# A change to a kernel

A Trainium2 kernel in Tile for eight cores. Each change is traced through the code before it is run; then its result is given, and at the end why.

## The inputs

From the reference program:

~~~python
kernel_name = 'mk_cond_seq_d2_seqx_r2_e56039'
~~~

The reference program's inputs, by name, type and shape, before any split over the cores:

~~~text
x: bfloat16 [8, 1024, 512]
cond_1024: bfloat16 [8, 512]
L0_cond_Wqkv: bfloat16 [512, 1536]
L0_cond_bqkv: bfloat16 [1536]
L0_cond_Wproj: bfloat16 [512, 512]
L0_cond_bproj: bfloat16 [512]
L0_cond_W1: bfloat16 [512, 2048]
L0_cond_b1: bfloat16 [2048]
L0_cond_W2: bfloat16 [2048, 512]
L0_cond_b2: bfloat16 [512]
L0_cond_Wt: bfloat16 [512, 3072]
L0_cond_bt: bfloat16 [3072]
L0_cond_g1: bfloat16 [512]
L0_cond_be1: bfloat16 [512]
L0_cond_g2: bfloat16 [512]
L0_cond_be2: bfloat16 [512]
L1_cond_w_proj: bfloat16 [1024, 512]
L1_cond_b_proj: bfloat16 [1024]
L1_cond_rms_weight: bfloat16 [512]
~~~

## The kernel

This version passes the check below.

~~~python
from collections import deque
import concourse.bass as bass
from concourse import mybir
from concourse.masks import make_identity
BF = mybir.dt.bfloat16
F32 = mybir.dt.float32
ALU = mybir.AluOpType
ACT = mybir.ActivationFunctionType
AX = mybir.AxisListType
CHUNKS = [(0, 256), (256, 256), (512, 256), (768, 128), (896, 128)]
MAGIC = 12582912.0
EPS_Q = 1e-5
def input_shard_spec():
    return {
        "x": (("core_a", "core_b", "hbm"), None, None),
        "cond_1024": (("core_a", "core_b", "hbm"), None),
    }
def kernel(tc, ins, outs):
    nc = tc.nc
    out = outs[0]
    g = lambda n: ins["L0_cond_" + n]
    l1 = lambda n: ins["L1_cond_" + n]
    x_d = ins["x"][0]
    c_d = ins["cond_1024"]
    PE, SC, DV = mybir.EngineType.PE, mybir.EngineType.Activation, mybir.EngineType.DVE
    from contextlib import ExitStack
    es = ExitStack()
    with es:
        P = es.enter_context(tc.sbuf_pool(name="const", bufs=1))
        w2b = es.enter_context(tc.sbuf_pool(name="work2", bufs=2))
        w1b = es.enter_context(tc.sbuf_pool(name="work1", bufs=1))
        sm = es.enter_context(tc.sbuf_pool(name="small", bufs=4))
        U = es.enter_context(tc.sbuf_pool(name="union", bufs=1))
        KB = 1024
        O_WT, O_WQKV, O_HT, O_XB, O_XN, O_WPJ, O_WL = 0, 24 * KB, 36 * KB, 44 * KB, 52 * KB, 56 * KB, 60 * KB
        O_WQ = 68 * KB
        O_PT = 70 * KB
        def pt_tile():
            return U.tile([128, 2, 512], BF, name="pt", tag="pt", bufs=10, offset=O_PT)
        ps_s = es.enter_context(tc.psum_pool(name="ps_s", bufs=3))
        ps_o = es.enter_context(tc.psum_pool(name="ps_o", bufs=1))
        ps_d = es.enter_context(tc.psum_pool(name="ps_d", bufs=1))
        def stile():
            return ps_s.tile([128, 2, 512], F32, name="s", tag="s")
        rowc = P.tile([4, 128], BF, name="rowc")
        rows = P.tile([44, 128], BF, name="rows")
        rows2 = P.tile([36, 128], BF, name="rows2")
        R = {}
        def ld_rows(eng, tile_, base, name, ap, off, n):
            eng.dma_start(
                out=tile_[off : off + n, :], in_=ap.rearrange("(a p) -> a p", p=128)
            )
            R[name] = base + off
        xb = U.tile([128, 8, 512], BF, name="xb", offset=O_XB)
        x_t = x_d.rearrange("(t p) f -> p t f", p=128)
        wt = U.tile([128, 4, 3072], BF, name="wt", offset=O_WT)
        wt_t = g("Wt").rearrange("(k p) n -> p k n", p=128)
        wqkv = U.tile([128, 4, 1536], BF, name="wqkv", offset=O_WQKV)
        wqkv_t = g("Wqkv").rearrange("(k p) n -> p k n", p=128)
        nc.sync.dma_start(out=xb[:, 0:2, :], in_=x_t[:, 0:2, :])
        ld_rows(nc.scalar, rowc, 0, "c", c_d[0], 0, 4)
        ld_rows(nc.sync, rows, 4, "bt", g("bt"), 0, 24)
        nc.sync.dma_start(out=xb[:, 2:4, :], in_=x_t[:, 2:4, :])
        ld_rows(nc.sync, rows, 4, "g1", g("g1"), 24, 4)
        ld_rows(nc.sync, rows, 4, "be1", g("be1"), 28, 4)
        nc.sync.dma_start(out=wt[:, :, 0:1024], in_=wt_t[:, :, 0:1024])
        ld_rows(nc.sync, rows, 4, "bqkv", g("bqkv"), 32, 12)
        nc.sync.dma_start(out=wqkv[:, :, 0:1024], in_=wqkv_t[:, :, 0:1024])
        nc.sync.dma_start(out=xb[:, 4:6, :], in_=x_t[:, 4:6, :])
        nc.sync.dma_start(out=xb[:, 6:8, :], in_=x_t[:, 6:8, :])
        nc.sync.dma_start(out=wqkv[:, :, 1024:1536], in_=wqkv_t[:, :, 1024:1536])
        ld_rows(nc.sync, rows2, 48, "g2", g("g2"), 0, 4)
        ld_rows(nc.sync, rows2, 48, "be2", g("be2"), 4, 4)
        ld_rows(nc.sync, rows2, 48, "b1", g("b1"), 8, 16)
        ld_rows(nc.sync, rows2, 48, "bp1", l1("b_proj"), 24, 8)
        ld_rows(nc.sync, rows2, 48, "rmsw", l1("rms_weight"), 32, 4)
        nc.sync.dma_start(out=wt[:, :, 1024:2048], in_=wt_t[:, :, 1024:2048])
        nc.sync.dma_start(out=wt[:, :, 2048:3072], in_=wt_t[:, :, 2048:3072])
        wpj = U.tile([128, 4, 512], BF, name="wpj", offset=O_WPJ)
        nc.sync.dma_start(out=wpj[:], in_=g("Wproj").rearrange("(k p) n -> p k n", p=128))
        bcs = P.tile([128, 5, 512], BF, name="bcs")
        for i, ap in enumerate(
            [g("bt")[1024:1536], g("bt")[2560:3072], g("bproj"), g("b2"), c_d[0]]
        ):
            nc.sync.dma_start(out=bcs[:, i, :], in_=ap[0:512].partition_broadcast(128))
        wl = U.tile([128, 8, 512], BF, name="wl", offset=O_WL)
        nc.sync.dma_start(out=wl[:], in_=l1("w_proj").rearrange("(a p) n -> p a n", p=128))
        w1 = P.tile([128, 4, 2048], BF, name="w1")
        nc.sync.dma_start(out=w1[:], in_=g("W1").rearrange("(k p) n -> p k n", p=128))
        w2 = P.tile([128, 16, 512], BF, name="w2")
        nc.sync.dma_start(out=w2[:], in_=g("W2").rearrange("(k p) n -> p k n", p=128))
        idb = P.tile([128, 128], BF, name="idb")
        make_identity(nc, idb[:])
        idf = P.tile([128, 128], F32, name="idf")
        mhalf = P.tile([128, 8], F32, name="mhalf")
        nc.vector.memset(mhalf[:], -0.5)
        onesf = P.tile([128, 128], F32, name="onesf")
        nc.vector.memset(onesf[:], 1.0)
        vaug = P.tile([128, 8, 16, 33], BF, name="vaug")
        nc.vector.memset(vaug[:, :, :, 32:33], 1.0)
        with tc.manual_schedule(engines={PE, SC, DV}):
            cols = P.tile([128, 48], F32, name="cols")
            cols2 = P.tile([128, 36], F32, name="cols2")
            warm = U.tile([128, 512], BF, name="warm", offset=O_WQ)
            nc.vector.memset(warm[:], 0.0)
            wps_ = stile()
            def warmup(n):
                for _ in range(n):
                    nc.tensor.matmul(wps_[:, 0, :], warm[:, 0:128], warm[:], start=True, stop=True)
            mv0 = sm.tile([128, 4, 2], F32, name="mv0")
            def bn0(t):
                st = sm.tile([128, 6], F32, name="st", tag="st")
                nc.vector.bn_stats(st[:], xb[:, t, :])
                nc.vector.bn_aggr(mv0[:, t, :], st[:])
            warmup(6)
            bn0(0)
            tps = stile()
            rps = tps[:, 0, :].bitcast(BF)
            nc.tensor.transpose(rps[:, 0:4], rowc[:, :], idb[0:4, 0:4])
            nc.vector.tensor_copy(cols[:, 0:4], rps[:, 0:4])
            warmup(4)
            bn0(1)
            def col(n, i=0, m=1):
                r = R[n] + i
                return cols[:, r : r + m] if r < 48 else cols2[:, r - 48 : r - 48 + m]
            th = sm.tile([128, 4], F32, name="th")
            nc.scalar.activation(th[:], col("c", 0, 4), ACT.Tanh, scale=0.5)
            sc1 = sm.tile([128, 4], F32, name="sc1")
            nc.vector.tensor_scalar(sc1[:], th[:], 0.5, 0.5, op0=ALU.mult, op1=ALU.add)
            sc = P.tile([128, 4], BF, name="sc")
            nc.vector.tensor_tensor(sc[:], sc1[:], col("c", 0, 4), op=ALU.mult)
            scb = U.tile([128, 4, 128], BF, name="scb", offset=O_WQ + KB)
            bn0(2)
            bn0(3)
            nc.tensor.transpose(rps[:, 4:48], rows[:, :], idb[0:44, 0:44])
            warmup(6)
            def tp_cols(ps, js):
                for n, j in enumerate(js):
                    for k in range(4):
                        nc.tensor.matmul(
                            ps[:, n : n + 1],
                            wt[:, k, j * 128 : (j + 1) * 128],
                            sc[:, k : k + 1],
                            start=(k == 0),
                            stop=(k == 3),
                        )
            def mod_pre(j0, nm):
                if nm in bt1s:
                    return bt1s[nm]
                bt1 = P.tile([128, 4], F32, name="bt1" + nm)
                nc.vector.tensor_scalar(bt1[:], col("bt", j0 + 4, 4), 1.0, None, op0=ALU.add)
                bt1s[nm] = bt1
                return bt1
            bt1s = {}
            def mod_coef(ps, j0, gn, bn, nm):
                bt1 = mod_pre(j0, nm)
                s1 = sm.tile([128, 4], F32, name="s1" + nm)
                nc.vector.tensor_tensor(s1[:], ps[:, 4:8], bt1[:], op=ALU.add)
                sh = sm.tile([128, 4], F32, name="sh" + nm)
                nc.vector.tensor_tensor(sh[:], ps[:, 0:4], col("bt", j0, 4), op=ALU.add)
                a = P.tile([128, 4], F32, name="a" + nm)
                nc.vector.tensor_tensor(a[:], s1[:], col(gn, 0, 4), op=ALU.mult)
                b = P.tile([128, 4], F32, name="b" + nm)
                nc.vector.tensor_tensor(b[:], s1[:], col(bn, 0, 4), op=ALU.mult)
                nc.vector.tensor_tensor(b[:], b[:], sh[:], op=ALU.add)
                return a, b
            tp1 = stile()[:, 0, :]
            tp_cols(tp1, range(0, 8))
            tail_mode = [False]
            def ln_stats(srcs, nm):
                n = len(srcs)
                mv = sm.tile([128, 4, 2], F32, name="mv" + nm, tag="mv")
                for i, s in enumerate(srcs):
                    st = sm.tile([128, 6], F32, name="st", tag="st")
                    nc.vector.bn_stats(st[:], s)
                    nc.vector.bn_aggr(mv[:, i, :], st[:])
                ve = sm.tile([128, 4], F32, name="ve" + nm, tag="ve")
                nc.vector.tensor_scalar(ve[:, 0:n], mv[:, 0:n, 1], 1e-5, None, op0=ALU.add)
                rs = sm.tile([128, 4], F32, name="rs" + nm, tag="rs")
                nc.gpsimd.tensor_tensor(rs[:, 0:n], ve[:, 0:n], mhalf[:, 0:n], op=ALU.pow)
                return mv, rs
            hT = U.tile([128, 4, 1024], BF, name="hT", offset=O_HT)
            qT = [P.tile([128, 1024], BF, name=f"qT{j}") for j in range(4)]
            kT = [P.tile([128, 1024], BF, name=f"kT{j}") for j in range(4)]
            xns = {}
            def ln1_norm(G, pr):
                if pr == 0:
                    xns[G] = U.tile([128, 4, 512], BF, name=f"xn{G}", offset=O_XN)
                xn = xns[G]
                ts = [4 * G + 2 * pr, 4 * G + 2 * pr + 1]
                if G == 0:
                    mv, rs = mv0, rs0
                else:
                    mv, rs = ln_stats([xb[:, t, :] for t in ts], f"g{G}{pr}")
                o = 2 * pr if G == 0 else 0
                for i, t in enumerate(ts):
                    nc.vector.tensor_scalar(
                        xn[:, 2 * pr + i, :], xb[:, t, :], mv[:, o + i, 0:1], rs[:, o + i : o + i + 1],
                        op0=ALU.subtract, op1=ALU.mult,
                    )
            def ln1_tr2(G):
                xn = xns[G]
                pb = stile()[:].rearrange("p a b -> p (a b)").bitcast(BF)
                for k in range(4):
                    for i in range(4):
                        nc.tensor.transpose(
                            pb[:, k * 512 + i * 128 : k * 512 + (i + 1) * 128],
                            xn[:, i, k * 128 : (k + 1) * 128], idb[:],
                        )
                for k in range(4):
                    nc.vector.tensor_scalar(
                        hT[:, k, G * 512 : (G + 1) * 512], pb[:, k * 512 : (k + 1) * 512],
                        a1[:, k : k + 1], b1m[:, k : k + 1], op0=ALU.mult, op1=ALU.add,
                    )
            def ln1_tr(G):
                xn = xns[G]
                for kp in range(2):
                    s = stile()
                    for kk in range(2):
                        pb = s[:, kk, :].bitcast(BF)
                        for i in range(4):
                            nc.tensor.transpose(
                                pb[:, i * 128 : (i + 1) * 128],
                                xn[:, i, (kp * 2 + kk) * 128 : (kp * 2 + kk + 1) * 128], idb[:],
                            )
                    for kk in range(2):
                        k = kp * 2 + kk
                        pb = s[:, kk, :].bitcast(BF)
                        dst = hT[:, k, G * 512 : (G + 1) * 512]
                        if kk == 0:
                            nc.vector.tensor_scalar(
                                dst, pb[:, 0:512], a1[:, k : k + 1], b1m[:, k : k + 1],
                                op0=ALU.mult, op1=ALU.add,
                            )
                        else:
                            nc.scalar.activation(
                                dst, pb[:, 0:512], ACT.Identity,
                                bias=b1m[:, k : k + 1], scale=a1[:, k : k + 1],
                            )
            def dps():
                return ps_d.tile([128, 512], F32, name="d", tag="d")
            def qk_mm(ps, ft, G):
                for k in range(4):
                    nc.tensor.matmul(
                        ps, wqkv[:, k, ft * 128 : (ft + 1) * 128],
                        hT[:, k, G * 512 : (G + 1) * 512], start=(k == 0), stop=(k == 3),
                    )
            def qk_ev(dst, ps, ft, G, act=False):
                if act:
                    nc.scalar.activation(
                        dst[:, G * 512 : (G + 1) * 512], ps, ACT.Identity, bias=col("bqkv", ft)
                    )
                else:
                    nc.vector.tensor_scalar(
                        dst[:, G * 512 : (G + 1) * 512], ps, col("bqkv", ft), None, op0=ALU.add
                    )
            def qk_proj(dst, ft, G):
                ps = dps()[:]
                qk_mm(ps, ft, G)
                qk_ev(dst, ps, ft, G)
            def qk_pair(j, G, act=False):
                s = stile()
                qk_mm(s[:, 0, :], 4 + j, G)
                qk_mm(s[:, 1, :], j, G)
                qk_ev(kT[j], s[:, 0, :], 4 + j, G)
                qk_ev(qT[j], s[:, 1, :], j, G, act)
            def v_mm(ps, t):
                for k in range(4):
                    nc.tensor.matmul(
                        ps, hT[:, k, t * 128 : (t + 1) * 128], wqkv[:, k, 1024:1536],
                        start=(k == 0), stop=(k == 3),
                    )
            def v_ev(ps, t):
                nc.vector.tensor_copy(
                    vaug[:, t, :, 0:32], ps.rearrange("p (h d) -> p h d", d=32)
                )
            def v_proj(t):
                ps = dps()[:]
                v_mm(ps, t)
                v_ev(ps, t)
            def v_pair(t):
                s = stile()
                for i in range(2):
                    v_mm(s[:, i, :], t + i)
                for i in range(2):
                    v_ev(s[:, i, :], t + i)
            ve0 = sm.tile([128, 4], F32, name="ve0")
            nc.vector.tensor_scalar(ve0[:], mv0[:, :, 1], 1e-5, None, op0=ALU.add)
            rs0 = sm.tile([128, 4], F32, name="rs0")
            nc.gpsimd.tensor_tensor(rs0[:], ve0[:], mhalf[:, 0:4], op=ALU.pow)
            nc.vector.tensor_copy(cols[:, 4:48], rps[:, 4:48])
            mod_pre(0, "m1")
            nc.vector.tensor_copy(idf[:], idb[:])
            ln1_norm(0, 0)
            ln1_norm(0, 1)
            a1, b1m = mod_coef(tp1, 0, "g1", "be1", "m1")
            ln1_tr(0)
            qk_pair(0, 0, act=True)
            nc.vector.tensor_copy(scb[:], sc[:].unsqueeze(2).to_broadcast([128, 4, 128]))
            ln1_norm(1, 0)
            ln1_norm(1, 1)
        with tc.manual_schedule(engines={PE, SC}):
            xr = P.tile([128, 8, 512], F32, name="xr")
            rw = P.tile([128, 2, 512], F32, name="rw")
            wrow, srow = (rw[:, i, :] for i in range(2))
            gb = P.tile([128, 2, 512], BF, name="gb")
            gate1, gate2 = (gb[:, i, :] for i in range(2))
            r1 = P.tile([128, 2, 512], BF, name="r1")
            wps = P.tile([128, 4, 512], BF, name="wps")
            b1c = P.tile([128, 16], F32, name="b1c")
            w2s = w2
            a2b = {}
            def f_rows2():
                ps = dps()
                pb = ps[:].bitcast(BF)
                nc.tensor.transpose(pb[:, 0:36], rows2[0:36, :], idb[0:36, 0:36])
                nc.vector.tensor_copy(cols2[:], pb[:, 0:36])
            def f_mod2():
                ps = dps()
                tp_cols(ps, range(12, 20))
                a2, b2 = mod_coef(ps, 12, "g2", "be2", "m2")
                b2b = P.tile([128, 4], BF, name="b2b")
                nc.vector.tensor_copy(b2b[:], b2[:])
                a2b["a2"], a2b["b2b"] = a2, b2b
            def f_w1bias():
                ps = dps()
                for f in range(16):
                    for k in range(4):
                        nc.tensor.matmul(
                            ps[:, f : f + 1], w1[:, k, f * 128 : (f + 1) * 128],
                            a2b["b2b"][:, k : k + 1], start=(k == 0), stop=(k == 3),
                        )
                nc.vector.tensor_tensor(b1c[:], ps[:, 0:16], col("b1", 0, 16), op=ALU.add)
                for k in range(4):
                    nc.vector.tensor_scalar(
                        w1[:, k, :], w1[:, k, :], a2b["a2"][:, k : k + 1], None, op0=ALU.mult
                    )
            def f_gate(dst, c0, bi):
                def f():
                    ps = dps()
                    for k in range(4):
                        nc.tensor.matmul(
                            ps[:], scb[:, k, :], wt[:, k, c0 : c0 + 512],
                            start=(k == 0), stop=(k == 3),
                        )
                    nc.vector.tensor_tensor(dst, ps[:], bcs[:, bi, :], op=ALU.add)
                return f
            bvb = P.tile([128, 4, 128], BF, name="bvb")
            def f_bv():
                nc.vector.tensor_copy(
                    bvb[:], col("bqkv", 8, 4).unsqueeze(2).to_broadcast([128, 4, 128])
                )
                ps = dps()
                for k in range(4):
                    nc.tensor.matmul(
                        ps[:], bvb[:, k, :], wpj[:, k, :], start=(k == 0), stop=(k == 3)
                    )
                rt = w2b.tile([128, 512], BF, name="rt", tag="wq2")
                nc.vector.tensor_tensor(rt[:], ps[:], bcs[:, 2, :], op=ALU.add)
                nc.vector.tensor_tensor(r1[:, 0, :], rt[:], gate1, op=ALU.mult)
                for t in range(8):
                    f_xr(t)
                for k in range(4):
                    nc.vector.tensor_tensor(wps[:, k, :], wpj[:, k, :], gate1, op=ALU.mult)
                nc.gpsimd.tensor_tensor(r1[:, 1, :], bcs[:, 3, :], gate2, op=ALU.mult)
            def f_xr(t):
                nc.gpsimd.tensor_tensor(xr[:, t, :], xb[:, t, :], r1[:, 0, :], op=ALU.add)
            def f_w2s(k0):
                nc.vector.tensor_tensor(
                    w2s[:, k0 : k0 + 2, :], w2[:, k0 : k0 + 2, :],
                    gate2.unsqueeze(1).to_broadcast([128, 2, 512]), op=ALU.mult,
                )
            def f_w2p(k):
                nc.gpsimd.tensor_tensor(w2s[:, k, :], w2[:, k, :], gate2, op=ALU.mult)
            def f_l1_a():
                cb = bcs[:, 4, :]
                am = sm.tile([128, 1], F32, name="am")
                nc.vector.tensor_reduce(
                    am[:], cb, axis=AX.X, op=ALU.max, apply_absolute_value=True
                )
                nc.vector.tensor_scalar(am[:], am[:], EPS_Q, None, op0=ALU.max)
                ivs = P.tile([128, 1], F32, name="ivs")
                nc.vector.tensor_scalar(ivs[:], am[:], 1.0 / 127.0, None, op0=ALU.mult)
                scl = P.tile([128, 1], F32, name="scl")
                nc.vector.reciprocal(scl[:], am[:])
                nc.vector.tensor_scalar(scl[:], scl[:], 127.0, None, op0=ALU.mult)
                cf = w1b.tile([128, 512], F32, name="cf", tag="cbt")
                nc.vector.tensor_scalar(cf[:], cb, scl[:], MAGIC, op0=ALU.mult, op1=ALU.add)
                nc.vector.tensor_scalar(
                    cf[:], cf[:], MAGIC + 127.0, MAGIC - 128.0, op0=ALU.min, op1=ALU.max
                )
                cq = U.tile([128, 512], BF, name="cq", offset=O_WQ)
                nc.vector.tensor_scalar(cq[:], cf[:], -MAGIC, None, op0=ALU.add)
                rsum = P.tile([128, 8], F32, name="rsum")
                a2b["cq"], a2b["rsum"], a2b["ivs"] = cq, rsum, ivs
            def f_l1_s(a):
                nc.vector.tensor_reduce(
                    a2b["rsum"][:, a : a + 1], wl[:, a, :], axis=AX.X, op=ALU.add,
                    apply_absolute_value=True,
                )
            def f_l1_b():
                rs1 = sm.tile([128, 1], F32, name="rs1")
                nc.vector.tensor_reduce(rs1[:], a2b["rsum"][:], axis=AX.X, op=ALU.add)
                ps = dps()
                nc.tensor.matmul(ps[:, 0:1], onesf[:], rs1[:], start=True, stop=True)
                mean = P.tile([128, 1], F32, name="mean")
                nc.vector.tensor_scalar(
                    mean[:], ps[:, 0:1], 1.0 / (1024 * 512), EPS_Q, op0=ALU.mult, op1=ALU.max
                )
                hi = P.tile([128, 2], F32, name="hi")
                nc.vector.tensor_scalar(hi[:, 0:1], mean[:], 0.5, None, op0=ALU.mult)
                nc.vector.tensor_scalar(hi[:, 1:2], mean[:], -0.5, None, op0=ALU.mult)
                emb = P.tile([128, 2, 8], F32, name="emb2")
                a2b["emb2"], a2b["mean"], a2b["hi"] = emb, mean, hi
            def f_l1_q(a, i):
                t3 = w2b.tile([128, 512], BF, name="wq3", tag="wq3")
                nc.vector.scalar_tensor_tensor(
                    t3[:], wl[:, a, :], a2b["hi"][:, i : i + 1], a2b["cq"][:],
                    op0=ALU.is_lt if i else ALU.is_gt, op1=ALU.mult,
                    accum_out=a2b["emb2"][:, i, a : a + 1],
                )
            def f_l1_c():
                emb = P.tile([128, 8], F32, name="emb")
                a2b["emb"] = emb
                e2 = a2b["emb2"]
                nc.vector.tensor_tensor(emb[:], e2[:, 0, :], e2[:, 1, :], op=ALU.subtract)
                nc.vector.tensor_scalar(
                    emb[:], emb[:], a2b["mean"][:], a2b["ivs"][:], op0=ALU.mult, op1=ALU.mult
                )
                nc.vector.tensor_tensor(emb[:], emb[:], col("bp1", 0, 8), op=ALU.add)
                wc = P.tile([128, 4], F32, name="wc")
                nc.vector.tensor_scalar(wc[:], emb[:, 0:4], 1.0, None, op0=ALU.add)
                nc.vector.tensor_tensor(wc[:], wc[:], col("rmsw", 0, 4), op=ALU.mult)
                a2b["wc"] = wc
            def f_l1_d(which):
                src = a2b["wc"][:, 0:4] if which == 0 else a2b["emb"][:, 4:8]
                cbt = w1b.tile([128, 4, 128], F32, name="cbt", tag="cbt")
                nc.vector.tensor_copy(cbt[:], src.unsqueeze(2).to_broadcast([128, 4, 128]))
                ps = dps()
                for k in range(4):
                    nc.tensor.matmul(
                        ps[:, k * 128 : (k + 1) * 128], cbt[:, k, :], idf[:],
                        start=True, stop=True,
                    )
                nc.vector.tensor_copy(wrow if which == 0 else srow, ps[:])
            chains = []
            def qt_pair(j):
                s = stile()
                for i in range(2):
                    qk_mm(s[:, i, :], j + i, 1)
                for i in range(2):
                    qk_ev(qT[j + i], s[:, i, :], j + i, 1)
            pre = {
                0: lambda: v_pair(0),
                1: lambda: qk_pair(1, 0),
                2: lambda: ln1_tr2(1),
                3: lambda: v_pair(4),
                4: lambda: v_pair(6),
                5: lambda: qk_pair(2, 0),
                6: lambda: qk_pair(3, 0),
            }
            def l1_fin():
                f_l1_c()
                f_l1_d(0)
            at = {
                0: lambda: v_proj(2),
                1: lambda: v_proj(3),
                2: lambda: qk_proj(kT[0], 4, 1),
                3: lambda: qk_proj(kT[1], 5, 1),
                4: f_rows2,
                5: lambda: qk_proj(kT[2], 6, 1),
                6: lambda: qk_proj(kT[3], 7, 1),
                7: f_mod2,
                8: f_gate(gate1, 1024, 0),
                9: f_gate(gate2, 2560, 1),
                10: f_bv,
                11: f_w1bias,
                12: lambda: qk_proj(qT[0], 0, 1),
                13: lambda: qk_proj(qT[1], 1, 1),
                14: f_l1_b,
                15: lambda: qk_proj(qT[2], 2, 1),
                16: lambda: qk_proj(qT[3], 3, 1),
            }
            side = deque()
            side.append((4, f_l1_a))
            for a in range(8):
                side.append((5, lambda a=a: f_l1_s(a)))
            for k0 in range(0, 8, 2):
                side.append((12, lambda k0=k0: f_w2s(k0)))
            for a in range(8):
                for i in range(2):
                    side.append((15, lambda a=a, i=i: f_l1_q(a, i)))
            side.append((15, f_l1_c))
            poolq = deque(range(8, 16))
            cond2 = deque([lambda: f_l1_d(0), lambda: f_l1_d(1)])
            def run_need(p):
                if p in pre:
                    pre.pop(p)()
            def take_side(p):
                if side and p >= side[0][0]:
                    side.popleft()[1]()
            def slot(p):
                if p >= 11 and poolq:
                    f_w2p(poolq.popleft())
                if p in at:
                    at.pop(p)()
                    take_side(p)
                    return
                if p > 15 and not side and cond2:
                    cond2.popleft()()
                    return
                for ch in sorted(eligible(), key=lambda c: c["q"][0][0] not in ("ot", "proj", "h2")):
                    q = ch["q"]
                    if p >= mlp_from and q[0][0] != "burst" and p >= q[0][1] + ch["p"]:
                        q.popleft()[2]()
                        ch["p"] = p
                        take_side(p)
                        return
                for _ in range(3):
                    take_side(p)
            def eligible():
                r = []
                for i, ch in enumerate(chains):
                    if ch["q"] and (ch["small"] or not any(c["q"] for c in chains[:i])):
                        r.append(ch)
                return r
            def burst_chain(p):
                for ch in eligible():
                    if ch["q"][0][0] == "burst" and p >= ch["p"] + ch["q"][0][1] and p > w2_ready:
                        return ch
                return None
            def l1_done():
                while side:
                    side.popleft()[1]()
                while cond2:
                    cond2.popleft()()
            mlp_from, w2_ready = 18, 19
            ev_tiles = {}
            tail_cc = []
            def ev_tile(tk):
                return U.tile(
                    [128, 8, 512], BF, name=f"every_{tk}",
                    offset=O_PT + (tk - 6) * 8 * KB if tk >= 6 else O_WT + (tk % 2) * 8 * KB,
                )
            def send(cc, recv, dst, src):
                inc = cc.remote_dma_broadcast_einops(
                    dst[:], src[:], remote_sem=recv, repeat="R p f -> S p R f"
                )
                cc.wait_inc(recv, inc, acquire=[dst[:]])
            def bcast(dst, src):
                if tail_cc:
                    send(tail_cc[0], tail_cc.pop(1), dst, src)
                    return
                with tc.collective(
                    replica_groups=[list(range(8))], shared_outs=[dst[:]], sems=1
                ) as cc:
                    send(cc, cc.sems[0], dst, src)
            def mlp_chunk(ci, p0, last):
                q0, Q = CHUNKS[ci]
                nq = Q // 128
                on = on_tiles[ci]
                t0 = q0 // 128
                st = {"u": 0}
                small = Q == 128
                nsm = ci - (len(CHUNKS) - 2)
                x1 = U.tile(
                    [128, nq, 512], F32, name=f"x1_{ci}",
                    offset=O_HT + ((4 + 2 * nsm) * KB if small else 0),
                )
                o_x1b = (6, 4)[nsm] if small else (ci % 2) * 6
                x1b = U.tile([128, nq, 512], F32, name=f"x1b_{ci}", offset=O_XB + o_x1b * KB)
                onT = U.tile(
                    [128, 4, Q], BF, name=f"onT_{ci}", offset=O_WPJ + ((2 + nsm) * KB if small else 0)
                )
                if small:
                    o_s = (O_XN + 2 * KB, O_WT + 20 * KB)[nsm]
                    xn2 = U.tile([128, nq, 512], BF, name=f"xn2_{ci}", offset=o_s)
                    h2T = U.tile([128, 4, Q], BF, name=f"h2T_{ci}", offset=o_s + KB)
                    o_h = (O_WQKV + 8 * KB, O_WT + 16 * KB)[nsm]
                else:
                    xn2 = w1b.tile([128, 2, 512], BF, name="xn2", tag="xn2")
                    h2T = w1b.tile([128, 4, 256], BF, name="h2T", tag="h2T")
                    o_h = O_WQKV
                h1 = U.tile([128, 16, Q], BF, name=f"h1_{ci}", offset=o_h)
                gT = h1
                def f_ot():
                    ps = dps()
                    pb = ps[:].bitcast(BF)
                    for k in range(4):
                        for qs in range(nq):
                            nc.tensor.transpose(
                                pb[:, k * Q + qs * 128 : k * Q + (qs + 1) * 128],
                                on[:, qs, k * 128 : (k + 1) * 128], idb[:],
                            )
                    nc.vector.tensor_copy(
                        onT[:, :, 0:Q], pb[:, 0 : 4 * Q].rearrange("p (k q) -> p k q", k=4)
                    )
                def f_proj(qs):
                    ps = dps()
                    for k in range(4):
                        nc.tensor.matmul(
                            ps[:], onT[:, k, qs * 128 : (qs + 1) * 128], wps[:, k, :],
                            start=(k == 0), stop=(k == 3),
                        )
                    nc.vector.tensor_tensor(x1[:, qs, :], ps[:], xr[:, t0 + qs, :], op=ALU.add)
                    mv, rs = ln_stats([x1[:, qs, :]], f"c{ci}{qs}")
                    nc.vector.tensor_scalar(
                        xn2[:, qs, :], x1[:, qs, :], mv[:, 0, 0:1], rs[:, 0:1],
                        op0=ALU.subtract, op1=ALU.mult,
                    )
                def f_h2():
                    for i in range(nq):
                        (nc.vector if tail_mode[0] else nc.gpsimd).tensor_tensor(x1b[:, i, :], x1[:, i, :], r1[:, 1, :], op=ALU.add)
                    ps = dps()
                    pb = ps[:].bitcast(BF)
                    for k in range(4):
                        for i in range(nq):
                            nc.tensor.transpose(
                                pb[:, k * Q + i * 128 : k * Q + (i + 1) * 128],
                                xn2[:, i, k * 128 : (k + 1) * 128], idb[:],
                            )
                    nc.vector.tensor_copy(
                        h2T[:, :, 0:Q], pb[:, 0 : 4 * Q].rearrange("p (k q) -> p k q", k=4)
                    )
                fpu = 512 // Q
                def w1_mm(ps, u):
                    for i in range(fpu):
                        f = u * fpu + i
                        for k in range(4):
                            nc.tensor.matmul(
                                ps[:, i * Q : (i + 1) * Q], w1[:, k, f * 128 : (f + 1) * 128],
                                h2T[:, k, 0:Q], start=(k == 0), stop=(k == 3),
                            )
                def w1_ev(ps, u):
                    nc.vector.tensor_tensor(
                        h1[:, u * fpu : (u + 1) * fpu, 0:Q],
                        ps.rearrange("p (f q) -> p f q", q=Q),
                        b1c[:, u * fpu : (u + 1) * fpu].unsqueeze(2).to_broadcast([128, fpu, Q]),
                        op=ALU.add,
                    )
                def f_w1(u):
                    st["u"] = u + 1
                    ps = dps()[:]
                    w1_mm(ps, u)
                    w1_ev(ps, u)
                def w1_pair(u):
                    s = stile()
                    for i in range(2):
                        w1_mm(s[:, i, :], u + i)
                    for i in range(2):
                        w1_ev(s[:, i, :], u + i)
                nu = 16 // fpu
                half = nu - 2 if nu == 8 else nu // 2
                hf = half * fpu
                def f_gelu(hh):
                    fs = slice(hf, 16) if hh else slice(0, hf)
                    nc.scalar.activation(gT[:, fs, 0:Q], h1[:, fs, 0:Q], ACT.Gelu)
                def f_burst(qk_next):
                    f_gelu(0)
                    for u in range(half, nu, 2):
                        w1_pair(u)
                    f_gelu(1)
                    r = qk_next()
                    f_w2h(0, 0)
                    f_w2h(0, 1)
                    return r
                def f_w2h(qs, part):
                    if part == 0:
                        st["d"] = dps()[:]
                    for k in range(part * 8, part * 8 + 8):
                        nc.tensor.matmul(
                            st["d"], gT[:, k, qs * 128 : (qs + 1) * 128], w2s[:, k, :],
                            start=(k == 0), stop=(k == 15),
                        )
                    if part == 1:
                        st["n"] = qs + 1
                        f_fin([qs], st["d"])
                def t_gelu(u, n):
                    nc.scalar.activation(
                        gT[:, u * fpu : (u + n) * fpu, 0:Q], h1[:, u * fpu : (u + n) * fpu, 0:Q], ACT.Gelu
                    )
                def t_w1(u):
                    w1_pair(u)
                    t_gelu(u, 1)
                    t_gelu(u + 1, 1)
                def t_w1s(u):
                    f_w1(u)
                    t_gelu(u, 1)
                def t_w2(part):
                    if part == 0:
                        st["s"] = stile()
                    f_w2(part)
                def tail_items(q):
                    r = []
                    for it in q:
                        if it[0] == "ot":
                            r.append((it[2], 0.5, 0.9))
                        elif it[0] == "proj":
                            r.append((it[2], 1.1, 2.9))
                        elif it[0] == "h2":
                            r.append((it[2], 0.5, 0.9))
                        elif it[0] == "burst":
                            u = st["u"]
                            if u:
                                r.append((lambda u=u: t_gelu(0, u), 0.0, 0.0))
                            if u % 2:
                                r.append((lambda u=u: t_w1s(u), 1.1, 0.0))
                                u += 1
                            for v in range(u, nu, 2):
                                r.append((lambda v=v: t_w1(v), 2.2, 2.6 if v + 2 >= nu else 0.0))
                            for part in range(4):
                                r.append((lambda part=part: t_w2(part), 1.1 * nq, 0.0))
                            break
                        elif it[0] == "w2":
                            r.append((it[2], 2.1, 0.0))
                    return r
                def f_w2(part):
                    for qs in range(nq):
                        f_w2q(qs, part)
                    if part == 3:
                        f_fin(range(nq))
                def f_w2q(qs, part):
                    ps = st["s"][:, qs, :]
                    for k in range(part * 4, part * 4 + 4):
                        nc.tensor.matmul(
                            ps, gT[:, k, qs * 128 : (qs + 1) * 128], w2s[:, k, :],
                            start=(k == 0), stop=(k == 15),
                        )
                def f_fin(qr, dsrc=None):
                    if not last:
                        l1_done()
                    ms = sm.tile([128, 2], F32, name="ms", tag="ms")
                    x2s, ys = [], []
                    for n, qs in enumerate(qr):
                        tk = t0 + qs
                        x2 = U.tile([128, 512], F32, name=f"x2_{tk}", offset=O_WL + (tk % 2) * 2 * KB)
                        x2s.append(x2)
                        nc.vector.tensor_tensor(x2[:], st["s"][:, qs, :] if dsrc is None else dsrc, x1b[:, qs, :], op=ALU.add)
                    for n, qs in enumerate(qr):
                        jk = w2b.tile([128, 512], BF, name="jk", tag="jk")
                        nc.vector.scalar_tensor_tensor(
                            jk[:], x2s[n][:], 1.0 / 512.0, x2s[n][:], op0=ALU.mult, op1=ALU.mult,
                            accum_out=ms[:, n : n + 1],
                        )
                    nc.vector.tensor_scalar(ms[:, 0:len(qr)], ms[:, 0:len(qr)], 1e-6, None, op0=ALU.add)
                    inv = sm.tile([128, 2], F32, name="inv", tag="inv")
                    nc.gpsimd.tensor_tensor(inv[:, 0:len(qr)], ms[:, 0:len(qr)], mhalf[:, 0:len(qr)], op=ALU.pow)
                    for n, qs in enumerate(qr):
                        tk = t0 + qs
                        y = U.tile([128, 512], F32, name=f"y_{tk}", offset=O_WL + 4 * KB + (tk % 2) * 2 * KB)
                        ys.append(y)
                        nc.vector.scalar_tensor_tensor(
                            y[:], x2s[n][:], inv[:, n : n + 1], wrow, op0=ALU.mult, op1=ALU.mult
                        )
                    for n, qs in enumerate(qr):
                        tk = t0 + qs
                        yo = U.tile([128, 512], BF, name=f"yo_{tk}", offset=O_WQ + (tk % 2) * KB)
                        (nc.vector if tail_mode[0] else nc.gpsimd).tensor_tensor(
                            yo[:], ys[n][:], srow, op=ALU.add
                        )
                        every = ev_tiles.pop(tk) if tk in ev_tiles else ev_tile(tk)
                        bcast(every, yo)
                        nc.sync.dma_start(
                            out=out[:, tk * 128 : tk * 128 + 128, :].rearrange("r p f -> p r f"), in_=every[:]
                        )
                q = deque()
                q.append(("ot", p0 + 1, f_ot))
                for qs in range(nq):
                    q.append(("proj", 1, lambda qs=qs: f_proj(qs)))
                q.append(("h2", 3 if ci == 0 else 2, f_h2))
                for u in range(half):
                    q.append(("w1", 1, lambda u=u: f_w1(u)))
                q.append(("burst", 1, f_burst))
                for qs in range(1, nq):
                    for part in range(2):
                        q.append(("w2", 1, lambda qs=qs, part=part: f_w2h(qs, part)))
                chains.append({"q": q, "st": st, "t0": t0, "nq": nq, "ci": ci, "small": small, "p": 0, "tail": tail_items})
            periods = []
            for ci, (q0, Q) in enumerate(CHUNKS):
                kpb = max(1, 512 // Q)
                for j in range(4):
                    for kb in range(8 // kpb):
                        periods.append((ci, j, kb, kpb))
            av_order = list(periods)
            periods[2:8] = [periods[i] for i in (4, 5, 2, 3, 6, 7)]
            on_tiles = {}
            o_ps = {}
            SCALE = 32.0**-0.5
            def emit_qk(p):
                ci, j, kb, kpb = periods[p]
                q0, Q = CHUNKS[ci]
                res = [stile(), stile()]
                for i in range(kpb):
                    kt = kb * kpb + i
                    for h in range(4):
                        nc.tensor.matmul(
                            res[h // 2][:, h % 2, i * Q : (i + 1) * Q],
                            kT[j][32 * h : 32 * h + 32, kt * 128 : (kt + 1) * 128],
                            qT[j][32 * h : 32 * h + 32, q0 : q0 + Q],
                            start=True, stop=True,
                        )
                return res
            def emit_exp(p, ss):
                ci, j, kb, kpb = periods[p]
                q0, Q = CHUNKS[ci]
                W = Q * kpb
                res = []
                for s in ss:
                    pt = pt_tile()
                    nc.scalar.activation(pt[:, :, 0:W], s[:, :, 0:W], ACT.Exp, scale=SCALE)
                    res.append(pt)
                return res
            def emit_av(p, key, pts):
                ci, j, kb, kpb = key
                q0, Q = CHUNKS[ci]
                nq = Q // 128
                if kb == 0:
                    o_ps["t"] = ps_o.tile([128, 2, 4, 33], F32, name="o", tag="o")
                o = o_ps["t"]
                for i in range(kpb):
                    kt = kb * kpb + i
                    for qs in range(nq):
                        for h in range(4):
                            nc.tensor.matmul(
                                o[:, qs, h, :],
                                pts[h // 2][:, h % 2, i * Q + qs * 128 : i * Q + (qs + 1) * 128],
                                vaug[:, kt, 4 * j + h, :],
                                start=(kt == 0 and qs == 0 and h == 0), stop=(kt == 7),
                                skip_group_check=True,
                            )
                if kb == 8 // kpb - 1:
                    if j == 0:
                        on_tiles[ci] = P.tile([128, CHUNKS[ci][1] // 128, 512], BF, name=f"on_{ci}")
                    on = on_tiles[ci]
                    rec = sm.tile([128, 2, 4], F32, name="rec", tag="rec")
                    nc.vector.reciprocal(rec[:, 0:nq, :], o[:, 0:nq, :, 32])
                    nc.vector.tensor_tensor(
                        on[:, 0:nq, j * 128 : (j + 1) * 128].rearrange("p q (h d) -> p q h d", d=32),
                        o[:, 0:nq, :, 0:32],
                        rec[:, 0:nq, :].unsqueeze(3).to_broadcast([128, nq, 4, 32]),
                        op=ALU.mult,
                    )
                    if j == 3:
                        mlp_chunk(ci, p + 1, ci == len(CHUNKS) - 1)
            NP = len(periods)
            ss = emit_qk(0)
            done = {}
            nav = 0
            def avs(p, upto, limit):
                nonlocal nav
                n = 0
                while nav < NP and n < limit and av_order[nav] in done and done[av_order[nav]][0] <= upto:
                    emit_av(p, av_order[nav], done.pop(av_order[nav])[1])
                    nav += 1
                    n += 1
            for p in range(NP):
                bc = burst_chain(p)
                if bc is not None:
                    pts = emit_exp(p, ss)
                    done[periods[p]] = (p, pts)
                    avs(p, p - 1, 2)
                    bc["p"] = p
                    ss = bc["q"].popleft()[2](lambda: emit_qk(p + 1) if p + 1 < NP else None)
                    continue
                run_need(p)
                nss = emit_qk(p + 1) if p + 1 < NP else None
                pts = emit_exp(p, ss)
                done[periods[p]] = (p, pts)
                avs(p, p - 1, 2)
                slot(p)
                ss = nss
            avs(NP, NP, NP)
            now = 0.0
            l1_done()
            tail_mode[0] = True
            tails = [[0.0, deque(ch["tail"](ch["q"]))] for ch in chains if ch["q"]]
            left = [ch for ch in chains if ch["q"]]
            tks = [ch["t0"] + n for ch in left for n in range(ch["st"].get("n", 0), ch["nq"])]
            for tk in tks:
                ev_tiles[tk] = ev_tile(tk)
            outs_t = [ev_tiles[tk] for tk in tks]
        with (
            tc.manual_schedule(engines={PE, SC, mybir.EngineType.Pool}),
            tc.collective(
                replica_groups=[list(range(8))], shared_outs=[e[:] for e in outs_t], sems=len(outs_t)
            ) as cc,
        ):
            if True:
                tail_cc.append(cc)
                tail_cc.extend(cc.sems)
                while any(t[1] for t in tails):
                    live = [t for t in tails if t[1]]
                    rdy = [t for t in live if t[0] <= now]
                    lead = [t for t in rdy if t[1][0][2] > 0.5]
                    t = lead[0] if lead else rdy[0] if rdy else min(live, key=lambda t: t[0])
                    now = max(now, t[0])
                    fn, cost, lat = t[1].popleft()
                    fn()
                    now += cost
                    t[0] = now + lat
~~~

## The check

Each version is built for the chip and then run in the instruction-level simulator with its race detector on. The run must end, and the outputs must be finite and agree with the reference within bounds. A version can fail by a data race, a semaphore race, a deadlock, NaN or inf, wrong values, a read of memory that it has not written, or a refusal by the build. The simulator fills memory that was never written with NaN and refuses most reads of bytes that still belong to an earlier tile. Tile gives a tile its slot at its first write; tiles of one tag take their slots in the order in which the code first writes them, while other ready work may be reordered; a deadlock over slots is found when the kernel is built. The race detector takes semaphore waits and drains, with what follows from them, as order. Queue order serves between TensorE's matmuls and transposes, except in the row-tile case below; on another engine it does not order a compute instruction's write after an earlier compute instruction's read, whatever the distance. It also counts as data races, when nothing orders them, two engines on one PSUM bank and 32-partition quadrant, reads included; two matmuls from different row tiles of one tiling mode into one bank and quadrant; and two Pool instructions in which different Q7 cores both read or both write the same 16 partitions, the cores being counted from each operand's start partition. A wait on an engine's compute instruction covers its earlier compute instructions. Most reads of SBUF or PSUM bytes last written under another tensor's name are refused, padding included.

## Change 1, to the kernel above

~~~diff
--- before.py
+++ after.py
@@ -7,7 +7,7 @@
 ALU = mybir.AluOpType
 ACT = mybir.ActivationFunctionType
 AX = mybir.AxisListType
-CHUNKS = [(0, 256), (256, 256), (512, 256), (768, 128), (896, 128)]
+CHUNKS = [(0, 256), (256, 256), (512, 128), (640, 128), (768, 128), (896, 128)]
 MAGIC = 12582912.0
 EPS_Q = 1e-5
 def input_shard_spec():
@@ -521,7 +521,10 @@
             def eligible():
                 r = []
                 for i, ch in enumerate(chains):
-                    if ch["q"] and (ch["small"] or not any(c["q"] for c in chains[:i])):
+                    if ch["q"] and not any(
+                        c["q"] for c in chains[: i - 1 if ch["small"] else i]
+                        if c["small"] == ch["small"]
+                    ):
                         r.append(ch)
                 return r
             def burst_chain(p):
@@ -562,18 +565,18 @@
                 t0 = q0 // 128
                 st = {"u": 0}
                 small = Q == 128
-                nsm = ci - (len(CHUNKS) - 2)
+                nsm = ci % 2
                 x1 = U.tile(
                     [128, nq, 512], F32, name=f"x1_{ci}",
                     offset=O_HT + ((4 + 2 * nsm) * KB if small else 0),
                 )
-                o_x1b = (6, 4)[nsm] if small else (ci % 2) * 6
+                o_x1b = (4, 10)[nsm] if small else (ci % 2) * 6
                 x1b = U.tile([128, nq, 512], F32, name=f"x1b_{ci}", offset=O_XB + o_x1b * KB)
                 onT = U.tile(
                     [128, 4, Q], BF, name=f"onT_{ci}", offset=O_WPJ + ((2 + nsm) * KB if small else 0)
                 )
                 if small:
-                    o_s = (O_XN + 2 * KB, O_WT + 20 * KB)[nsm]
+                    o_s = (O_WT + 22 * KB, O_WT + 20 * KB)[nsm]
                     xn2 = U.tile([128, nq, 512], BF, name=f"xn2_{ci}", offset=o_s)
                     h2T = U.tile([128, 4, Q], BF, name=f"h2T_{ci}", offset=o_s + KB)
                     o_h = (O_WQKV + 8 * KB, O_WT + 16 * KB)[nsm]
~~~

### Trace

1. The diff, hunk by hunk.
   - `CHUNKS`: the third 256-row chunk becomes two of 128. There are six chains: 0 and 1 large, 2 to 5 small.
   - `eligible()`: a large chain waits for earlier large chains. A small chain `i` waits for the small chains in `chains[: i - 1]`.
   - `nsm = ci % 2`: selects SBUF offsets of `x1`, `onT`, `h1` for small chunks.
   - `o_x1b`: small `x1b` goes to `O_XB` + 4 or + 10 KB.
   - `o_s`: small `xn2`/`h2T` go to `O_WT` + 22 or + 20 KB.

   No tag or semaphore is edited directly. The order in which chain items reach PE and the tag `"d"` changes through `eligible()`.

2. Do the shapes fit? For Q = 128, `kpb` = 4, so each small chunk has 8 periods. The total is 2·16 + 4·8 = 64, as before (3·16 + 2·8). A small chunk has `nq` = 1, `fpu` = 4, `nu` = 4, `half` = 2. The `on_` tiles take 2+2+1+1+1+1 = 8 KB per partition, equal to the old 2+2+2+1+1. `periods[2:8]` still lies in chunk 0. This closes.

3. Do the SBUF ranges collide, in KB from the union base?
   - `x1`: large 36–40, small 40–42 or 42–44.
   - `x1b`: chunk 0 at 44–48, chunk 1 at 50–54, small 48–50 or 54–56.
   - `onT`: large 56–58, small 58–59 or 59–60.
   - `xn2`+`h2T`: 22–24 or 20–22; `h1`: large 24–32, small 32–36 or 16–20.
   - `ev_tile` for tk < 6: 0–16.

   All are disjoint among chunks of different parity. The old users (`wt`, `wqkv`, `hT`, `xb`, `xn1`, `wpj`) have their last reads by period 16, in the `pre` and `at` items, while chain work starts at `mlp_from` = 18. Chunks 2 and 4 share offsets, but chunk 4 needs `chains[:3]`'s small queue (chunk 2) empty, and chunk 5 needs 2 and 3 empty. The offsets close for the main loop.

4. When do chains appear? `avs(p, p - 1, 2)` finishes a chunk one period after its last one. The chunks end their periods at 15, 31, 39, 47, 55, 63, so `mlp_chunk` runs at p = 16, 32, 40, 48, 56, 64. With `p0 + 1`, the `"ot"` items become due at 18, 34, 42, 50, 58, 66.

5. Run chain 0. `side` has 1 + 8 + 4 + 16 + 1 = 30 items. Slots 4 to 16 take 13, and p = 17 takes three, leaving 14. Chain 0: `ot` 18, `proj` 19 and 20 (11 left). Slots 21 and 22 have nothing due (`h2` lag 3) and take three each (5 left). `h2` 23, `w1` 24–27, side empty after 27. Slots 28 and 29 go to `cond2`. `w1` 30 and 31, which makes six for `half` = 6. Burst at 32, `w2` at 33 and 34. Nothing else is eligible between 33 and 34, since chain 1 is large and waits for chain 0.

6. Run chain 1: `ot` 35, `proj` 36, 37, `h2` 39 (lag 2), `w1` 40, 41. Chain 2 is now eligible beside it, being small with no small chain in `chains[:1]`. The sort puts `ot`, `proj`, `h2` first: chain 2 `ot` 42, `proj` 43. At 44 its `h2` is not due (43 + 2 = 45), so chain 1 gets `w1`. Chain 2 `h2` 45. Chain 1 `w1` at 46, 47, 48, which makes six. The burst is due at 49, and `burst_chain(49)` takes it. It issues both `f_w2h(0, 0)` and `f_w2h(0, 1)`, leaving two `"w2"` items for `qs` = 1.

7. Slots after the burst. Chain 3 is eligible too, since `chains[:2]` holds only large chains.
   - p = 50: chain 3 `ot`, first by the sort.
   - p = 51: chain 3 `proj`, `ch["p"]` = 51.
   - p = 52: chain 3's `h2` needs 51 + 2 = 53 and fails the test; the loop moves on to chain 1, whose `"w2"` needs 49 + 1. It runs `f_w2h(1, 0)`.
   - p = 53: chain 3 `h2` is due and sorts first; it runs.
   - p = 54: chain 1 runs `f_w2h(1, 1)`.

   So an `f_h2` lies between the two halves of one accumulation.

8. Question: can `f_h2` run between them? Part 0 does `st["d"] = dps()[:]` and writes matmuls k = 0..7. Part 1 writes k = 8..15 into the same `st["d"]`, and then `f_fin([qs], st["d"])` reads it. `f_h2` does `ps = dps()` and writes transposes into it. All take tag `"d"` from `ps_d`, opened with `bufs=1`. The tile of p = 53 gets the slot at its first write, a PE transpose, only after the p = 52 tile is released. That release depends on every accessor of the tile, including the part 1 matmuls and the vector read at p = 54.

9. Could the scheduler escape by moving part 1 ahead? The block is `tc.manual_schedule(engines={PE, SC})`, and the transposes and part 1 matmuls are both PE instructions, written in the order 53 then 54. The transpose waits for the release, and the release waits for matmuls behind that transpose on PE. A second slot does not exist: `ps_s` takes 3 × 2 banks, `ps_o` 1 and `ps_d` 1, so all 8 banks that the Trainium skill's PSUM page gives are in use. This suspicion stays open as a cycle.

10. Does the unchanged order contain this interleaving? Formerly chunk 2 was large and could not step beside chain 1. Chain 1's burst came at 46 and `w2` at 47 and 48 back to back, with no small chain until 56. The held accumulator was never split by another `dps()`, so the count agrees with the passing code.

11. The remaining places, briefly. Had it gone on: chain 1 empty at 54, chain 2 `w1` 55, 56, burst 57; chain 4 `ot` 58, `proj` 59, `h2` 61; chain 3 `w1` 60, 62 and burst 63. Only chains 4 and 5 would reach the tail, with opposite `nsm`, tk 6 and 7, and `ev_tile` at `O_PT`. `x2`, `y` and `yo` would still follow tk order. No second fault shows there.

12. Weighing: offsets, shapes and tail are consistent. The one finding is a single-slot PSUM tile held from p = 52 to p = 54 with a new tile of the same tag first written at p = 53 on the same ordered engine. It follows from fixed Python counts, so it holds on every schedule, and a slot cycle is met when the kernel is built, before any data is compared. The forecast is a deadlock over tag `"d"`.

Verdict before the run: it deadlocks (chance of passing: 4 in 100).

### Result

The version deadlocked.

~~~text
concourse.bass_interp.DeadlockException: Deadlock detected!
Tile d_3081 (needed by I-3082, InstMatmult from kernel.py::621) is waiting for a slot of tag 'd' (without tag= or offset=, a tile's tag is its name) of pool 'ps_d' (bufs=1); all of that tag's slots are held by d_3032.
If the tiles on a line above must be live at the same time, raise bufs= for their tag or give some of them another tag.
Core 0, ins I-3083, InstMatmult from kernel.py::621 deadlocked waiting for instruction I-3082, InstMatmult from kernel.py::621 to start in instruction I-3083
Core 0, ins I-3084, InstMatmult from kernel.py::621 deadlocked waiting for instruction I-3083, InstMatmult from kernel.py::621 to start in instruction I-3084
Core 0, ins I-3086, InstTensorCopy from kernel.py::625 deadlocked waiting for instruction I-3084, InstMatmult from kernel.py::621 to complete in instruction I-3086
Core 0, ins I-3086, InstTensorCopy from kernel.py::625 deadlocked waiting for instruction I-3083, InstMatmult from kernel.py::621 to complete in instruction I-3086
Core 0, ins I-3086, InstTensorCopy from kernel.py::625 deadlocked waiting for instruction I-3082, InstMatmult 
~~~

## Trying a fix

Steps 7 to 9 found it: d_3081, first written by I-3082 at line 621 in `f_h2`, lacks the one `ps_d` slot, held by d_3032, evidently the half-finished `st["d"]`. This repair keeps both `"w2"` halves adjacent; the sort key decides this without another bank.

~~~diff
--- before.py
+++ after.py
@@ -510,5 +510,5 @@
                     cond2.popleft()()
                     return
-                for ch in sorted(eligible(), key=lambda c: c["q"][0][0] not in ("ot", "proj", "h2")):
+                for ch in sorted(eligible(), key=lambda c: c["q"][0][0] not in ("ot", "proj", "h2", "w2")):
                     q = ch["q"]
                     if p >= mlp_from and q[0][0] != "burst" and p >= q[0][1] + ch["p"]:
~~~

The stable sort now puts chain 1's `"w2"` before chain 3's `"ot"`, so the halves run at 50 and 51. Chain 3 follows at 52, 53 and 55; chain 2 bursts at 57, chain 3 at 63, leaving chains 4 and 5 for the tail. No burst falls between the halves and no memory is added. The remaining risk is a fault in the new small-chunk offsets or collectives that the deadlock hid; the recount shows none. Chance of passing: 86 in 100.

The patched version passed the check.

The run confirms that with `"w2"` in the sort key the kernel builds and its outputs agree; the patched version was not run on a chip. The patch cures the fault for the check. It gives up one overlap: chain 3's `ot` and `proj` move behind chain 1's two halves. The key serves by chain index and because no burst is due in between; a hold on the open accumulator in `slot` and `burst_chain` would not depend on these counts.

## Why change 1 failed

A tag with `bufs=1` gives its slot to a new tile only when the earlier tile's last accessor is done, and on an engine in written order no accessor of the earlier tile may stand behind the new tile's first write. The rule comes from the pool and from `manual_schedule(engines={PE, SC})`. Before the change chunk 2 was large and not eligible beside chain 1, so no other `dps()` fell between its `w2` halves.

On a chip. The build stops while the instructions are being ordered, so no program exists and nothing reaches a chip.

The trace in hindsight. The forecast was right. Step 7 decided it: the lag of `h2` opens p = 52 to part 0 and lets `f_h2` in at 53, before part 1 at 54; steps 8 and 9 turn that into the slot cycle. Steps 5 and 6 hold on a recount: 14 side items are left after p = 17, and the bursts fall at 32 and 49. One sentence is false: step 3 calls all ranges disjoint among chunks of different parity, but the large chunks 0 and 1 share 36–40 for `x1`, 56–58 for `onT` and 24–32 for `h1`. That does no harm, because `eligible()` lets chain 1 start only when chain 0's queue is empty. The message settles the doubt left open in step 9. By the counts, the patched version runs chain 3's `h2` at 55 and chain 2's `w1` at 54 and 56, and from chain 2's burst at 57 it follows step 11. It passed.

To carry over. When a change lets more chains interleave over slots, look for a tile, such as an accumulator, kept across two calls of `slot` in a pool tag with no slot to spare (here `bufs=1`), and step the calls to see whether another user of that tag can land between its uses on an engine kept in written order.
